# A change to a kernel

A Trainium2 kernel in raw Bass. Each change is traced through the code before it is run; then its result is given, and at the end why.

## The inputs

From the reference program:

~~~python
kernel_name = 'mk_adaln_ffn_d2_seqx_r4_2fdb32'
~~~

The reference program's inputs, by name, type and shape:

~~~text
x: float32 [64, 64, 512]
itok_B_1_198: int32 [64]
itok_B_0_6: int32 [64]
L0_cond_weights: float32 [200, 64, 64]
L0_ffn_gate_cp: float32 [8134]
L0_ffn_up_cp: float32 [8134]
L0_ffn_down_cp: float32 [8134]
L1_cond_W: float32 [512, 512]
L1_cond_A: float32 [8, 16, 512]
L1_cond_Bm: float32 [8, 512, 16]
L1_cond_scalings: float32 [8]
L1_ffn_gate_w: float32 [8, 512]
L1_ffn_gate_proj: float32 [8, 352, 512]
L1_ffn_up_proj: float32 [8, 352, 512]
L1_ffn_down_proj: float32 [8, 512, 352]
~~~

## The kernel

This version passes the check below. Parts that the changes do not touch are left out, as marked.

~~~python
from contextlib import ExitStack
import numpy as np
import concourse.bass as bass
from concourse import mybir
F32 = mybir.dt.float32
F32R = mybir.dt.float32r
I32 = mybir.dt.int32
U32 = mybir.dt.uint32
U8 = mybir.dt.uint8
ACT = mybir.ActivationFunctionType
ALU = mybir.AluOpType
AX = mybir.AxisListType
P = 128
BATCH, SEQ, D = 64, 64, 512
TOK = BATCH * SEQ
DK = D // P
INTER = 2048
IC = INTER // P
# ... lines 19 to 21 left out
TILE = 256
NT = TOK // TILE
SUB = TILE // P
INNER = 4
RING, LAG = 8, 3
GU_BANKS = 4
LTILE = 512
LNT = TOK // LTILE
LSUB = LTILE // P
NSUB = TOK // P
GROUPS = 8
GROUP = INTER // GROUPS
PIECES, POW = 5, 4
KNOTS, KNOT_W, KNOT_GAP, KNOT_STEP = 4, 18, 129, 16
NPOLY = PIECES * POW
NRAW = KNOTS * KNOT_W
NF = NPOLY + NRAW
# ... lines 39 to 44 left out
FC = 3
# ... lines 46 to 60 left out
def spline_constants():
# ... lines 62 to 75 left out
    mom = np.zeros((D, GROUPS, PIECES, POW))
    tabp = np.zeros((INTER, PIECES, POW, 4))
    tabr = np.zeros((INTER, KNOTS, KNOT_W, 5))
    for g in range(GROUPS):
        at = np.arange(g * GROUP, (g + 1) * GROUP)
# ... lines 81 to 134 left out
def index_constants():
    p = np.arange(P)
    tok = (np.arange(NSUB)[None] * P + p[:, None]).astype(np.float32)
    small = np.zeros((P, 128), np.float32)
# ... lines 139 to 148 left out
def view(ap, offset, dims):
    return bass.AP(tensor=ap.tensor, offset=ap.offset + offset, ap=[list(ap.ap[0])] + [list(d) for d in dims])
def build(nc, io):
# ... lines 152 to 167 left out
    with top:
        def alloc(stack):
            def sb(name, shape, dt=F32):
                return stack.enter_context(nc.sbuf_tensor(name, shape, dt))
# ... lines 172 to 174 left out
        psum = [top.enter_context(nc.psum_tensor(f"bank{i}", [P, 512], F32)) for i in range(8)]
        sb = alloc(top)
        ident = sb("ident", [P, P])
        small = sb("small", [P, 128])
# ... lines 179 to 181 left out
        idle = sb("idle", [P, 64])
        staging = sb("staging", [P, DK * D + 3 * D])
        x_both = sb("x_both", [P, 2, SUB, XW])
        x_in, x_res = x_both[:, 0], x_both[:, 1, :, 0:D]
# ... lines 186 to 189 left out
        def load_x(sp, t):
            sp.dma_start(x_in[:, :, 0:D], x_tiles[bass.ds(t, 1)].rearrange("a p s h -> p (a s) h")).then_inc(x_loaded, 16)
# ... lines 192 to 202 left out
        mom = sbm("mom", [P, DK, GROUPS * NPOLY])
# ... lines 204 to 206 left out
        prepare(nc, io, kc, alloc, sem, psum, ident, small, lower, ones, tok_ids, mom, cond_idx, gu_hi, gu_lo, down_hi, down_lo,
                cp_padded, down_natural, table_dram, z_dram, out, staging, x_in, load_x)
        first_ffn(nc, io, alloc, sem, psum, ident, small, idle, x_tiles, out_tiles, cond_rows, cond_idx, mom,
# ... lines 210 to 213 left out
        def load_expert(sp, e, wait):
# ... lines 215 to 222 left out
            for a in range(2):
                sp.dma_start(down[:, :, :, a, :], expert_down_dram[2 * e + a].rearrange("p (l f d) -> p l f d", l=2, f=FC)).then_inc(weights_loaded, 16)
# ... lines 225 to 237 left out
        layer_weights(nc, io, alloc, sem, psum, ident, small, w_hi, w_lo, a_hi, a_lo, adapter_scale, layer_tiles, x1, x1_loaded,
                      raw_w, raw_a, raw_b, raw_r, w_loaded, raw_loaded, x1_stored, split_stored)
        adapted_layer(nc, alloc, sem, psum, ident, small, idle, lower, ones, tok_ids, layer_tiles, z_tiles, x1, x1_loaded,
                      w_hi, w_lo, a_hi, a_lo, adapter_scale, chosen, table_dram, load_expert, staging, x_both, ctl, chosen_at, ctl_ready)
        layer.close()
        experts(nc, alloc, sem, psum, ident, small, idle, slots, weights_loaded, load_expert, table_dram, z_dram, out,
                ctl, chosen_at, ctl_ready)
def prepare(nc, io, kc, alloc, sem, psum, ident, small, lower, ones, tok_ids, mom, cond_idx, gu_hi, gu_lo, down_hi, down_lo,
            cp_padded, down_natural, table_dram, z_dram, out, staging, x_in, load_x):
    with ExitStack() as scope:
        sb = alloc(scope)
# ... lines 249 to 281 left out
        filled, before, drained = ([sem(f"piece_{n}{i}") for i in range(3)] for n in ("filled", "before", "drained"))
# ... lines 283 to 290 left out
        with nc.Block() as block:
            @block.sync
            def _(sp):
                sp.dma_start(view(rows_gu[:, :, :, :], 0, [[1, 8 * PIECE_D]]), kc["c_tabd"]).then_inc(tabd_loaded, 16)
# ... lines 295 to 300 left out
                for k in range(KNOTS):
# ... lines 302 to 304 left out
                    if k == 1:
                        sp.dma_start(mom[:, :, :].rearrange("p k n -> p (k n)"), kc["c_mom"].rearrange("p k n -> p (k n)")).then_inc(mom_loaded, 16)
# ... lines 307 to 343 left out
            def _(pe):
# ... lines 345 to 361 left out
                for n in range(16):
# ... lines 363 to 366 left out
                    nc.tensor.matmul(psum[2 * i + 1][:, :], powers_r[:, 2 * c + 1, :], coef_t[:, g, :],
                                     start=True, stop=True).then_inc(filled[i], 1)
# ... lines 369 to 378 left out
            def _(act):
# ... lines 380 to 392 left out
                act.dma_start(small[:, :], kc["c_small"]).then_inc(consts_loaded, 16)
# ... lines 394 to 400 left out
                nc.scalar.activation(ones_r, ones[0:1, :], ACT.Copy).then_inc(ones_ready, 1)
                act.wait_ge(powers_loaded, 16)
                nc.scalar.activation(powers_r[:, :, :], powers[:, :, :], ACT.Copy).then_inc(powers_done, 1)
                act.wait_ge(consts_loaded, 48)
                for n in range(16):
                    act.wait_ge(past_filled, n + 1)
                    nc.scalar.activation(past[:, n // 4, n % 4, :], psum[n % 4][:, :], ACT.Relu, bias=small[:, 5:6], scale=-1.0).then_inc(past_set, 1)
# ... lines 408 to 410 left out
                for g in range(T_USES):
                    act.wait_ge(t_filled[g % 2], g // 2 + 1)
                    nc.scalar.activation(coef_t[:, g, :], psum[6 + g % 2][:, :], ACT.Copy).then_inc(t_drained[g % 2], 1)
                for n in range(16):
                    i = n % 3
                    act.wait_ge(filled[i], n // 3 + 1)
                    nc.scalar.activation(place(n), psum[2 * i][:, :].rearrange("p (a b c) -> p a b c", a=4, c=4),
                                         ACT.Copy).then_inc(before[i], 1)
                def gu_highs(m):
                    for u in range(4 * m, 4 * m + 4):
                        act.wait_ge(gu_filled, u + 1)
                        nc.scalar.activation(gu_target(u)[0], psum[u][0:NF, :], ACT.Copy).then_inc(gu_high, 1)
                def down_highs(first, end):
                    for q in range(first, end):
                        nc.scalar.activation(down_hi[:, q, :], dense[:, q, :], ACT.Copy).then_inc(down_high, 1)
                gu_highs(0)
                act.wait_ge(gathered, 16 * IC)
# ... lines 428 to 432 left out
            def _(dve):
# ... lines 434 to 467 left out
                nc.vector.tensor_tensor(to[:, :, 3, :].bitcast(F32R), flat, to[:, :, 0, :], ALU.subtract).then_inc(parts_done, 1)
# ... lines 469 to 473 left out
                def pieces(m):
                    dve.wait_ge(win_loaded[m], 16 * IC)
# ... lines 476 to 510 left out
def layer_weights(nc, io, alloc, sem, psum, ident, small, w_hi, w_lo, a_hi, a_lo, adapter_scale, layer_tiles, x1, x1_loaded,
                  raw_w, raw_a, raw_b, raw_r, w_loaded, raw_loaded, x1_stored, split_stored):
    with ExitStack() as scope:
        sb = alloc(scope)
# ... lines 515 to 520 left out
        NB = 4
        filled = [sem(f"lw_filled{i}") for i in range(NB)]
        drained = [sem(f"lw_drained{i}") for i in range(NB)]
# ... lines 524 to 537 left out
        with nc.Block() as block:
            @block.sync
            def _(sp):
                sp.wait_ge(x1_stored, 16 * NT)
                sp.dma_start(x1[0][:, :, :], layer_tiles[0]).then_inc(x1_loaded[0], 16)
                sp.wait_ge(split_stored, 32 * NT)
            @block.tensor
            def _(pe):
                pe.wait_ge(w_loaded, 16)
                for u in range(USES):
# ... lines 548 to 552 left out
                    if u < A_USE:
                        for c in range(DK):
                            ins = nc.tensor.transpose(bank[:, c * P:(c + 1) * P], raw_w[:, c, (u - W_USE) * P:(u - W_USE + 1) * P], ident[:, :])
                    elif u == A_USE:
                        for c in range(DK):
                            ins = nc.tensor.transpose(bank[:, c * P:(c + 1) * P], raw_a[:, c * P:(c + 1) * P], ident[:, :])
                    elif u == RT_USE:
                        for c in range(DK):
                            ins = nc.tensor.transpose(bank[:, c * NE:(c + 1) * NE], raw_r[0:NE, c * P:(c + 1) * P], ident[0:NE, 0:NE])
                    elif u == B_USE:
                        for c in range(DK):
                            ins = nc.tensor.transpose(bank[:, c * P:(c + 1) * P],
                                                      raw_b[:, c * P:(c + 1) * P], ident[:, :])
# ... lines 566 to 574 left out
                    ins.then_inc(filled[i], 1)
            @block.scalar
            def _(act):
                act.dma_start(adapt_i[:, :], io["adapter"].rearrange("(a n) -> a n", a=1).to_broadcast([P, BATCH])).then_inc(ints_loaded, 16)
                act.dma_start(scale_all[:, :], io["scalings"].rearrange("(a n) -> a n", a=1).to_broadcast([P, NA])).then_inc(ints_loaded, 16)
                for u in range(USES):
                    act.wait_ge(filled[u % NB], u // NB + 1)
                    if u == RT_USE:
                        nc.scalar.activation(r_t[:, :, :].rearrange("p c e -> p (c e)"), psum[u % NB][:, 0:DK * NE], ACT.Copy).then_inc(rt_done, 1)
# ... lines 584 to 587 left out
                    nc.scalar.activation(hi, filled_part(u, w), ACT.Copy).then_inc(high_done, 1)
            @block.vector
            def _(dve):
# ... lines 591 to 597 left out
                for n, u in enumerate(u for u in range(USES) if u != RT_USE):
                    if u == A_USE:
                        dve.wait_ge(ints_loaded, 32)
                        link(nc.vector.tensor_copy(adapt_f[:, :], adapt_i[:, :]))
                        link(nc.vector.tensor_tensor(scale_pick[:, :], scale_all[:, :], small[:, 8:8 + NA], ALU.mult))
                        link(nc.vector.tensor_reduce(scale_own[:, :], scale_pick[:, :], AX.X, ALU.add))
                        link(nc.vector.tensor_scalar(adapter_scale[:, :], adapt_f[:, :], small[:, 1:2], scale_own[:, 0:1], ALU.is_equal, ALU.mult))
                    hi, lo, w = target(u)
                    dve.wait_ge(high_done, n + 1)
                    nc.vector.tensor_tensor(lo, filled_part(u, w), hi.bitcast(F32), ALU.subtract).then_inc(drained[u % NB], 1)
def first_ffn(nc, io, alloc, sem, psum, ident, small, idle, x_tiles, out_tiles, cond_rows, cond_idx, mom,
              x_in, x_res, x_loaded, x1_stored, split_stored, load_x, load_layer_weights, gu_hi, gu_lo, down_hi, down_lo, gate_up_dram, expert_down_dram):
    with ExitStack() as scope:
        sb = alloc(scope)
        x_t = sb("x_t", [P, D])
        cond_now = sb("cond_now", [P, SUB], I32)
        cond_w = sb("cond_w", [P, SUB, SEQ])
        pair = sb("pair", [P, SUB, 2, P], F32R)
        pair_hi, pair_lo = pair[:, :, 0, :], pair[:, :, 1, :]
# ... lines 617 to 623 stand in the diff
        split_gu = sb("split_gu", [P, 2, DK, FD], F32R)
        split_down = sb("split_down", [P, 2, FC, D // 2], F32R)
        GU, OUT, FEAT, PREP = list(range(GU_BANKS)), [4, 5], 6, 7
        filled = [sem(f"filled{i}") for i in range(8)]
        drained = [sem(f"drained{i}") for i in range(8)]
        res_loaded = sem("res_loaded")
        pads_set, now_set = sem("pads_set"), sem("now_set")
        cond_loaded, pair_high, pair_done = sem("cond_loaded"), sem("pair_high"), sem("pair_done")
        mom_high, raw_high, f_high, f_done = (sem(n) for n in ("mom_high", "raw_high", "f_high", "f_done"))
        raw_loaded, split_high = sem("raw_loaded"), sem("split_high")
# ... lines 634 to 652 stand in the diff
        assert NT == 2 * NE and len(PART_AT) == PARTS
        def part_rows(i):
# ... lines 655 to 660 stand in the diff
                elif has_last:
                    down(t - 1, IC + c - LAG)
                if has_last and c == LAG - 1:
                    add(t - 1)
                if has_next and c in PREP_AT:
                    prep(t + 1, *PREP_AT[c])
                if has_next and c in FEAT_AT:
                    features(t + 1, FEAT_AT[c])
                if c in PART_AT:
                    part(t, PART_AT[c])
# ... lines 671 to 680 stand in the diff
                schedule(t, True, True, chunk, down, add, prep, features, part)
            schedule(NT - 1, False, True, chunk, down, add, prep, features, part)
            for c in range(IC - LAG, IC):
                down(NT - 1, c)
            add(NT - 1)
        with nc.Block() as block:
            @block.sync
            def _(sp):
                def load_res(t):
                    sp.dma_start(x_res[:, :, :], x_tiles[bass.ds(t, 1)].rearrange("a p s h -> p (a s) h")).then_inc(res_loaded, 16)
                def store_x1(t):
                    for s in range(SUB):
# ... lines 693 to 699 stand in the diff
                    sp.wait_ge(x1_stored, 16 * (t + 1))
                down_halves = io["down_proj"].rearrange("e (a q p) f -> (e a) p q f", a=2, p=P)
                def load_part(t, name, e):
                    src = io[name][bass.ds(e, 1)]
                    sp.dma_start(raw_gu[:, 0:2, :], src[:, 0:2 * P, :].rearrange("a (c p) d -> p (a c) d", p=P)).then_inc(raw_loaded, 16)
                    sp.dma_start(raw_gu[0:REM, 2, :], src[:, 2 * P:FD, :].rearrange("a p d -> p (a d)")).then_inc(raw_loaded, 16)
                    sp.dma_start(raw_down[:, :, :], down_halves[bass.ds(t, 1)].rearrange("a p q f -> p (a q) f")).then_inc(raw_loaded, 16)
                def store_part(t):
                    sp.wait_ge(drained[PREP], use_part(t, PARTS - 1) + 2)
# ... lines 709 to 719 left out
                for first, end, name in ((1, NE - 1, "gate_proj"), (NE - 1, NT - 2, "up_proj")):
                    with sp.Fori(first, end) as t:
# ... lines 722 to 726 left out
                for t in (NT - 2, NT - 1):
# ... lines 728 to 730 left out
                    if t < NT - 1:
                        load_part(t + 1, "up_proj", t + 1 - NE)
                store_x1(NT - 1)
            @block.gpsimd
            def _(pool):
                nc.gpsimd.memset(x_in[:, :, D:XW], 0.0)
                nc.gpsimd.memset(pair[:, :, :, :].bitcast(F32), 0.0).then_inc(pads_set, 1)
                places = [0]
                def alone():
                    at = places[0]
                    places[0] += 1
                    nc.gpsimd.tensor_tensor(idle[:, at:at + 1], small[:, 0:1], small[:, 0:1], ALU.add)
                def gather_cond(t):
                    nc.gpsimd.tensor_copy(cond_now[:, :], cond_idx[:, bass.ds(SUB * t, SUB)]).then_inc(now_set, 1)
                    pool.wait_ge(now_set, t + 1)
                    alone()
                    for s in range(SUB):
                        nc.gpsimd.indirect_dma_start(cond_w[:, s, :], None, cond_rows,
                                                     bass.IndirectOffsetOnAxis(ap=cond_now[:, s:s + 1], axis=0)).then_inc(cond_loaded, 16)
                def features(t, g):
                    pool.wait_ge(f_high, GROUPS * t + g + 1)
# ... lines 752 to 757 stand in the diff
                        if gather and c == IC // 2:
                            pool.wait_ge(pair_done, t + 2)
                            alone()
                            gather_cond(t + 2)
                        if has_next and c in FEAT_AT:
                            features(t + 1, FEAT_AT[c])
# ... lines 764 to 772 stand in the diff
            @block.tensor
            def _(pe):
                def product(bank, lh, ll, rh, rl, last):
                    nc.tensor.matmul(bank, lh, rh, start=True, stop=False)
                    nc.tensor.matmul(bank, lh, rl, start=False, stop=False)
                    ins = nc.tensor.matmul(bank, ll, rh, start=False, stop=True)
                    if last is not None:
                        ins.then_inc(last, 1)
# ... lines 781 to 797 stand in the diff
                    for s in range(SUB):
                        at, both = psum[bank][0:NF, s * 2 * P:(s + 1) * 2 * P], pair[:, s, :, :].rearrange("p l n -> p (l n)")
                        nc.tensor.matmul(at, feat_hi[:, s, g, :], both, start=True, stop=False)
                        ins = nc.tensor.matmul(at[:, 0:P], feat_lo[:, s, g, :], pair_hi[:, s, :], start=False, stop=True)
                    ins.then_inc(filled[bank], 1)
                def chunk(t, c):
                    g, bank = c * P // GROUP, GU[c % GU_BANKS]
                    if c % (GROUP // P) == 0:
                        pe.wait_ge(f_done, GROUPS * t + g + 1)
                    pe.wait_ge(drained[bank], use_gu(t, c) + 1)
                    cols = slice(c * P, (c + 1) * P)
                    for m in range(2):
                        product(psum[bank][:, m * TILE:(m + 1) * TILE], gu_hi[:, m, cols], gu_lo[:, m, cols], f_hi[:, g, :], f_lo[:, g, :],
                                filled[bank] if m else None)
                def down(t, c):
                    pe.wait_ge(in_done, IC * t + c + 1)
                    for s in range(SUB):
# ... lines 815 to 819 left out
                        ins = nc.tensor.matmul(psum[bank][:, :], in_lo[:, c % RING, rows], down_hi[:, c, :], start=False, stop=(c == IC - 1))
                        if c == IC - 1:
                            ins.then_inc(filled[bank], 1)
                def part(t, i):
                    if i == 0:
                        pe.wait_ge(raw_loaded, 48 * (t + 1))
                    pe.wait_ge(drained[PREP], use_part(t, i) + 1)
                    if i < DK:
                        for f in range(FC):
                            rows = part_rows(f)
                            ins = nc.tensor.transpose(psum[PREP][:, f * P:f * P + rows], raw_gu[0:rows, f, i * P:(i + 1) * P], ident[0:rows, 0:rows])
                    else:
                        f = i - DK
                        rows = part_rows(f)
                        for q in range(2):
                            ins = nc.tensor.transpose(psum[PREP][0:rows, q * P:(q + 1) * P], raw_down[:, q, f * P:f * P + rows], ident[:, :])
                    ins.then_inc(filled[PREP], 1)
                steps(pe, chunk, down, nothing, prep, features, part)
            @block.scalar
            def _(act):
                def pairs(t):
                    act.wait_ge(cond_loaded, 16 * SUB * (t + 1))
                    for half in range(2):
                        rows = slice(64 * half, 64 * half + 64)
                        ins = nc.scalar.activation(pair_hi[rows, :, rows], cond_w[rows, :, :], ACT.Copy)
                    ins.then_inc(pair_high, 1)
# ... lines 846 to 860 stand in the diff
                def features(t, g):
                    act.wait_ge(drained[feat_bank(t, g)], use_feat(t, g) + 2)
                    nc.scalar.activation(f_hi[:, g, :], f_sum[g % 2][:, :], ACT.Copy).then_inc(f_high, 1)
                def chunk(t, c):
                    bank = GU[c % GU_BANKS]
                    act.wait_ge(filled[bank], use_gu(t, c) + 1)
                    nc.scalar.activation(silu[c % GU_BANKS][:, :], psum[bank][:, 0:TILE], ACT.Silu).then_inc(silu_done, 1)
                def part(t, i):
                    if i == 0 and not (isinstance(t, int) and t == 0):
                        act.wait_ge(split_stored, 32 * t)
                    act.wait_ge(filled[PREP], use_part(t, i) + 1)
                    if i < DK:
                        nc.scalar.activation(split_gu[:, 0, i, :], psum[PREP][:, 0:FD], ACT.Copy).then_inc(split_high, 1)
# ... lines 874 to 879 stand in the diff
            def _(dve):
                for i in range(8):
                    nc.vector.nop().then_inc(drained[i], 1)
                def pairs(t):
                    dve.wait_ge(pair_high, t + 1)
                    for half in range(2):
                        rows = slice(64 * half, 64 * half + 64)
                        ins = nc.vector.tensor_tensor(pair_lo[rows, :, rows], cond_w[rows, :, :], pair_hi[rows, :, rows].bitcast(F32), ALU.subtract)
                    ins.then_inc(pair_done, 1)
                def prep(t, s, moments):
                    if not moments:
                        if s == 0 and not first_tile(t):
                            pairs(t)
                        dve.wait_ge(raw_high, SUB * t + s + 1)
                        raw = view(x_in[:, :, :], s * XW, [[KNOT_STEP, GROUPS], [KNOT_GAP, KNOTS], [1, KNOT_W]])
                        part = lambda f: f[:, s, :, NPOLY:NF].rearrange("p g (k w) -> p g k w", k=KNOTS)
# ... lines 896 to 903 stand in the diff
                    bank = feat_bank(t, g)
                    dve.wait_ge(filled[bank], use_feat(t, g) + 1)
                    if not (first_tile(t) and g < 2):
                        dve.wait_ge(f_done, GROUPS * t + g - 1)
                    nc.vector.tensor_reduce(f_sum[g % 2][:, :].rearrange("p (s n) -> p s n", s=SUB),
                                            view(psum[bank][0:NF, :], 0, [[2 * P, SUB], [1, P], [P, 2]]), AX.X, ALU.add).then_inc(drained[bank], 1)
                def high_inner(t, c):
                    dve.wait_ge(drained[GU[c % GU_BANKS]], use_gu(t, c) + 2)
                    nc.vector.tensor_copy(in_hi[:, c % RING, :], inner[c % INNER][:, :]).then_inc(in_high, 1)
                def chunk(t, c):
                    bank = GU[c % GU_BANKS]
                    dve.wait_ge(silu_done, IC * t + c + 1)
                    if not isinstance(t, int) or t > 0 or c >= INNER:
                        dve.wait_ge(in_done, IC * t + c - INNER + 1)
                    nc.vector.tensor_tensor(inner[c % INNER][:, :], silu[c % GU_BANKS][:, :], psum[bank][:, TILE:2 * TILE],
                                            ALU.mult).then_inc(drained[bank], 1)
                    high_inner(t, c)
                def add(t):
                    dve.wait_ge(res_loaded, 16 * (t + 1))
                    for s in range(SUB):
                        dve.wait_ge(filled[OUT[s]], t + 1)
                        nc.vector.tensor_tensor(x_res[:, s, :], psum[OUT[s]][:, :], x_res[:, s, :], ALU.add).then_inc(drained[OUT[s]], 1)
                def part(t, i):
                    dve.wait_ge(split_high, PARTS * t + i + 1)
                    if i < DK:
                        nc.vector.tensor_tensor(split_gu[:, 1, i, :], psum[PREP][:, 0:FD], split_gu[:, 0, i, :].bitcast(F32),
                                                ALU.subtract).then_inc(drained[PREP], 1)
                    else:
                        rows = part_rows(i - DK)
                        nc.vector.tensor_tensor(split_down[0:rows, 1, i - DK, :], psum[PREP][0:rows, 0:D // 2],
                                                split_down[0:rows, 0, i - DK, :].bitcast(F32), ALU.subtract).then_inc(drained[PREP], 1)
                nc.vector.memset(split_down[REM:P, :, FC - 1, :].bitcast(F32), 0.0)
                dve.wait_ge(pads_set, 1)
                steps(dve, chunk, nothing, add, prep, features, part)
def adapted_layer(nc, alloc, sem, psum, ident, small, idle, lower, ones, tok_ids, layer_tiles, z_tiles, x1, x1_loaded,
                  w_hi, w_lo, a_hi, a_lo, adapter_scale, chosen, table_dram, load_expert, staging, x_both, ctl, chosen_at, ctl_ready):
    with ExitStack() as scope:
        sb = alloc(scope)
# ... lines 942 to 945 left out
        z_out = [view(place, 0, [[WIDE, LSUB], [1, WIDE]]) for place in (staging[:, :], x_both[:, :, :, :])]
        top1, top2, at = sb("top1", [P, LSUB]), sb("top2", [P, LSUB]), sb("at", [P, LSUB])
        below, masked, *picked, both, pos = (view(staging[:, :], LSUB * WIDE + i * LSUB * NE, [[NE, LSUB], [1, NE]]) for i in range(6))
# ... lines 949 to 952 left out
        def spare(*shape):
            free[0] -= int(np.prod(shape))
            assert free[0] >= taken
            return view(staging[:, :], free[0], [[int(np.prod(shape[i + 1:])), n] for i, n in enumerate(shape)])
# ... lines 957 to 960 left out
        past_end, past_blocks = (view(staging[:, :], i * COLS * (NE - 1), [[NE - 1, COLS], [1, NE - 1]]) for i in range(2))
        place_step, counted = sem("place_step"), sem("counted")
        X1T, XA, RANKS, Z = [0, 1], 2, 3, [[4, 5], [6, 7]]
        filled = [sem(f"al_filled{i}") for i in range(8)]
        drained = [sem(f"al_drained{i}") for i in range(8)]
# ... lines 966 to 981 left out
        with nc.Block() as block:
            @block.sync
            def _(sp):
                def body(t, n, b, has_next, first):
                    if has_next:
                        if not (first and b == 0):
                            sp.wait_ge(filled[X1T[1]], use(t, LSUB - 1) - LSUB // 2 + 1)
                        sp.dma_start(x1[1 - b][:, :, :], layer_tiles[bass.ds(t + 1, 1)].rearrange("a p s h -> p (a s) h")).then_inc(x1_loaded[1 - b], 16)
                    if first:
                        load_expert(sp, b, False)
# ... lines 992 to 996 left out
            def _(pool):
                def body(t, n, b, has_next, first):
                    if not (first and b == 0):
                        pool.wait_ge(idle_done, t)
                    pool.wait_ge(entries_ready, t + 1)
                    nc.gpsimd.tensor_tensor(idle[:, 0:1], small[:, 0:1], small[:, 0:1], ALU.add).then_inc(idle_done, 1)
                    for k in range(2):
                        for s in range(LSUB):
                            nc.gpsimd.indirect_dma_start(table_dram, bass.IndirectOffsetOnAxis(ap=row_i[:, k, s:s + 1], axis=0),
                                                         entry[:, s, k, :], None).then_inc(entries_stored, 16)
# ... lines 1007 to 1009 left out
            def _(pe):
                def transpose(t, n, b, s):
                    if s == 0:
                        pe.wait_ge(x1_loaded[b], 16 * (n + 1))
                    bank = X1T[s % 2]
                    pe.wait_ge(drained[bank], use(t, s) + 1)
                    for k in range(DK):
                        ins = nc.tensor.transpose(psum[bank][:, k * P:(k + 1) * P], x1[b][:, s, k * P:(k + 1) * P], ident[:, :])
                    ins.then_inc(filled[bank], 1)
                def ranks(t):
                    pe.wait_ge(both_ready, t + 1)
                    nc.tensor.matmul(psum[RANKS][:, 0:LSUB * NE], lower[:, :], both[:, :, :].rearrange("p s e -> p (s e)"), start=True, stop=False)
                    nc.tensor.matmul(psum[RANKS][:, 0:LSUB * NE], ones[:, :], chosen[:, 0:LSUB, :].rearrange("p s e -> p (s e)"),
                                     start=False, stop=True).then_inc(filled[RANKS], 1)
                def body(t, n, b, has_next, first):
                    for s in (LSUB - 2, LSUB - 1):
                        pe.wait_ge(drained[X1T[s % 2]], use(t, s) + 2)
                    hi, lo = x1t_hi[b], x1t_lo[b]
                    pe.wait_ge(drained[XA], t + 1)
                    for k in range(DK):
                        nc.tensor.matmul(psum[XA][:, :], a_hi[:, k, :], hi[:, k, :], start=(k == 0), stop=False)
                        nc.tensor.matmul(psum[XA][:, :], a_hi[:, k, :], lo[:, k, :], start=False, stop=False)
                        ins = nc.tensor.matmul(psum[XA][:, :], a_lo[:, k, :], hi[:, k, :], start=False, stop=(k == DK - 1))
                    ins.then_inc(filled[XA], 1)
                    def product(s, half, chunks):
                        bank, rows = Z[s % 2][half], slice(s * P, (s + 1) * P)
                        if 0 in chunks:
                            pe.wait_ge(drained[bank], use(t, s) + 1)
                        for k in chunks:
                            x_high, x_low = (hi[:, k, rows], lo[:, k, rows]) if k < DK else (xa_hi[:, rows], xa_lo[:, rows])
                            for i, (x, w) in enumerate(((x_high, w_hi), (x_high, w_lo), (x_low, w_hi))):
                                last = k == DK and i == 2
                                ins = nc.tensor.matmul(psum[bank][:, 0:HALFW], x, w[:, k, half * HALFW:(half + 1) * HALFW],
                                                       start=(k == 0 and i == 0), stop=last)
                        if DK in chunks:
                            ins.then_inc(filled[bank], 1)
                    for s in range(2):
                        if has_next:
                            transpose(t + 1, n + b, 1 - b, s)
                        product(s, 1, range(DK))
                    pe.wait_ge(xa_done, t + 1)
                    for s in range(2):
                        product(s, 1, [DK])
                    for s in range(2, LSUB):
                        if has_next:
                            transpose(t + 1, n + b, 1 - b, s)
                        product(s, 1, range(DK + 1))
                    for s in range(LSUB):
                        product(s, 0, range(DK + 1))
                        if s == LSUB - 2:
                            ranks(t)
# ... lines 1061 to 1065 left out
            def _(act):
                def transpose(t, b, s):
                    act.wait_ge(filled[X1T[s % 2]], use(t, s) + 1)
                    nc.scalar.activation(x1t_hi[b][:, :, s * P:(s + 1) * P], psum[X1T[s % 2]][:, :].rearrange("p (k n) -> p k n", k=DK),
                                         ACT.Copy).then_inc(x1t_high, 1)
# ... lines 1071 to 1073 left out
                def body(t, n, b, has_next, first):
                    act.wait_ge(drained[XA], t + 2)
                    nc.scalar.activation(xa_hi[:, :], xa[:, :], ACT.Copy).then_inc(xa_high, 1)
                    def copy(s, half):
                        bank = Z[s % 2][half]
                        act.wait_ge(filled[bank], use(t, s) + 1)
                        nc.scalar.activation(z_out[b][:, s, half * HALFW:(half + 1) * HALFW], psum[bank][:, 0:HALFW], ACT.Copy).then_inc(drained[bank], 1)
                    if has_next:
                        transpose(t + 1, 1 - b, 0)
                        transpose(t + 1, 1 - b, 1)
                    if not first:
                        act.wait_ge(z_stored[b], 16 * n)
                    copy(0, 1)
                    copy(1, 1)
                    for s in range(2, LSUB):
                        if has_next:
                            transpose(t + 1, 1 - b, s)
                        copy(s, 1)
                    for s in range(LSUB):
                        copy(s, 0)
                        if s == LSUB - 2:
                            shares(t)
                    for bank in (*Z[0], *Z[1]):
                        act.wait_ge(drained[bank], use(t, LSUB - 1) + 2)
                    act.dma_start(z_tiles[bass.ds(t, 1)].rearrange("a p s h -> p (a s) h"), z_out[b][:, :, 0:D]).then_inc(z_stored[b], 16)
# ... lines 1099 to 1102 left out
            def _(dve):
# ... lines 1104 to 1107 left out
                def transpose(t, b, s):
                    cols = slice(s * P, (s + 1) * P)
                    dve.wait_ge(x1t_high, LSUB * t + s + 1)
                    nc.vector.tensor_tensor(x1t_lo[b][:, :, cols], psum[X1T[s % 2]][:, :].rearrange("p (k n) -> p k n", k=DK),
                                            x1t_hi[b][:, :, cols].bitcast(F32), ALU.subtract).then_inc(drained[X1T[s % 2]], 1)
# ... lines 1113 to 1125 left out
                def choose(t, b):
# ... lines 1127 to 1133 left out
                    nc.vector.tensor_tensor(gap[:, :], top2[:, :], top1[:, :], ALU.subtract).then_inc(gap_ready, 1)
# ... lines 1135 to 1140 left out
                def enter(t, first):
                    links[0] = FIRST_LINKS
                    dve.wait_ge(filled[RANKS], t + 1)
# ... lines 1144 to 1158 left out
                def body(t, n, b, has_next, first):
                    dve.wait_ge(filled[XA], t + 1)
                    batches = LTILE // SEQ
                    own = adapter_scale[:, bass.ds(batches * t, batches)]
                    nc.vector.tensor_tensor(xa[:, :].rearrange("p (b c) -> p b c", b=batches), psum[XA][:, :].rearrange("p (b c) -> p b c", b=batches),
                                            own.rearrange("p (b c) -> p b c", c=1).to_broadcast([P, batches, SEQ]), ALU.mult).then_inc(drained[XA], 1)
                    dve.wait_ge(xa_high, t + 1)
                    nc.vector.tensor_tensor(xa_lo[:, :], xa[:, :], xa_hi[:, :].bitcast(F32), ALU.subtract).then_inc(xa_done, 1)
                    for s in range(LSUB):
                        if has_next:
                            transpose(t + 1, 1 - b, s)
                    choose(t, b)
                    enter(t, first and b == 0)
# ... lines 1172 to 1213 left out
def experts(nc, alloc, sem, psum, ident, small, idle, slots, weights_loaded, load_expert, table_dram, z_dram, out,
            ctl, chosen_at, ctl_ready):
    with ExitStack() as scope:
        sb = alloc(scope)
# ... lines 1218 to 1227 left out
        ZT, GATE, UP, HT, OUT, SORTED = 0, 1, 2, 3, [4, 5], 7
        filled = [sem(f"ex_filled{i}") for i in range(6)]
        drained = [sem(f"ex_drained{i}") for i in range(6)]
# ... lines 1231 to 1233 left out
        with nc.Block() as block:
            @block.sync
            def _(sp):
# ... lines 1237 to 1241 left out
                for e in range(SLOTS, NE):
                    end = 2 * COLS + e - SLOTS
                    blocks = sp.value_load(ctl[0:1, end:end + 1], min_val=1, max_val=BLOCKS)
                    sp.wait_ge(filled[HT], blocks + 1)
                    load_expert(sp, e, True)
            @block.gpsimd
            def _(pool):
# ... lines 1249 to 1251 left out
                def alone():
                    at = places[0]
# ... lines 1254 to 1272 left out
                def body(j, n, b, more, first):
                    set_scatter(j - 1, 1 - b)
                    if more:
                        pool.wait_ge(filled[ZT], j + 1)
                        alone()
                        gather(j + 2, b)
                    scatter(j - 1, n - 1 + b, 1 - b, first)
                gather(0, 0)
                gather(1, 1)
                pool.wait_ge(filled[ZT], 1)
# ... lines 1283 to 1294 left out
            def _(pe):
# ... lines 1296 to 1303 left out
                def transpose_z(j, n, b):
# ... lines 1305 to 1308 left out
                    ins.then_inc(filled[ZT], 1)
                def gate_up(j, slot):
                    pe.wait_ge(drained[ZT], j + 2)
                    for bank, high, low in ((GATE, GH, GL), (UP, UH, UL)):
# ... lines 1313 to 1319 left out
                        ins.then_inc(filled[bank], 1)
                def transpose_h(j):
# ... lines 1322 to 1325 left out
                    ins.then_inc(filled[HT], 1)
                def down(j, n, b, slot):
# ... lines 1328 to 1335 left out
                    ins.then_inc(filled[OUT[b]], 1)
# ... lines 1337 to 1343 left out
                def body(j, n, b):
                    transpose_h(j - 1)
                    now = slot_of(j)
                    wait_weights(j)
                    gate_up(j, now)
                    transpose_z(j + 1, n + b, 1 - b)
                    down(j - 1, n - 1 + b, 1 - b, slot_of(j - 1))
# ... lines 1351 to 1361 left out
            def _(act):
                def high_h(j):
                    act.wait_ge(filled[HT], j + 1)
                    nc.scalar.activation(ht_hi[:, :, :].rearrange("p f n -> p (f n)"), psum[HT][:, 0:FP], ACT.Copy).then_inc(ht_high, 1)
                def gate(j):
                    act.wait_ge(filled[GATE], j + 1)
                    act.wait_ge(drained[UP], j + 1)
                    nc.scalar.activation(silu_g[:, :], psum[GATE][:, 0:FD], ACT.Silu).then_inc(drained[GATE], 1)
                def high_z(j):
                    act.wait_ge(filled[ZT], j + 1)
                    nc.scalar.activation(zt_hi[:, :, :].rearrange("p k n -> p (k n)"), psum[ZT][:, :], ACT.Copy).then_inc(zt_high, 1)
# ... lines 1373 to 1381 left out
            def _(dve):
# ... lines 1383 to 1388 left out
                def low_z(j):
                    dve.wait_ge(zt_high, j + 1)
                    nc.vector.tensor_tensor(zt_lo[:, :, :].rearrange("p k n -> p (k n)"), psum[ZT][:, :],
                                            zt_hi[:, :, :].rearrange("p k n -> p (k n)").bitcast(F32), ALU.subtract).then_inc(drained[ZT], 1)
                def low_h(j):
                    dve.wait_ge(ht_high, j + 1)
                    nc.vector.tensor_tensor(ht_lo[:, :, :].rearrange("p f n -> p (f n)"), psum[HT][:, 0:FP],
                                            ht_hi[:, :, :].rearrange("p f n -> p (f n)").bitcast(F32), ALU.subtract).then_inc(drained[HT], 1)
                def multiply(j):
                    dve.wait_ge(drained[GATE], j + 2)
                    dve.wait_ge(filled[UP], j + 1)
                    nc.vector.tensor_tensor(hid[:, 0:FD], silu_g[:, :], psum[UP][:, 0:FD], ALU.mult).then_inc(drained[UP], 1)
                def weigh(j, n, b, first):
                    dve.wait_ge(filled[OUT[b]], n + 1)
# ... lines 1403 to 1406 left out
                def body(j, n, b, first):
                    low_h(j - 1)
                    multiply(j)
                    low_z(j + 1)
                    weigh(j - 1, n - 1 + b, 1 - b, first)
# ... lines 1412 to 1438 left out
~~~

## The check

Each version is built for the chip and then run in the instruction-level simulator with its race detector on. The run must end, and the outputs must be finite and agree with the reference within bounds. A version can fail by a data race, a semaphore race, a deadlock, NaN or inf, wrong values, a read of memory that it has not written, or a refusal by the build. The simulator fills memory that was never written with NaN and refuses most reads of bytes that still belong to an earlier tile.

## Change 1, to the kernel above

~~~diff
--- before.py
+++ after.py
@@ -617,7 +617,9 @@
         feat_hi, feat_lo = sb("feat_hi", [P, SUB, GROUPS, NF], F32R), sb("feat_lo", [P, SUB, GROUPS, NF], F32R)
         f_sum = [sb(f"f_sum{b}", [NF, TILE]) for b in range(2)]
         f_hi, f_lo = sb("f_hi", [NF, GROUPS, TILE], F32R), sb("f_lo", [NF, GROUPS, TILE], F32R)
-        silu = [sb(f"silu{b}", [P, TILE]) for b in range(GU_BANKS)]
+        silu_all = sb("silu_all", [P, GU_BANKS, TILE])
+        silu = [silu_all[:, b, :] for b in range(GU_BANKS)]
+        x_t_first = view(silu_all[:, :, :], 0, [[1, D]])
         inner = [sb(f"inner{b}", [P, TILE]) for b in range(INNER)]
         in_hi, in_lo = sb("in_hi", [P, RING, TILE], F32R), sb("in_lo", [P, RING, TILE], F32R)
         raw_gu, raw_down = sb("raw_gu", [P, FC, D]), sb("raw_down", [P, 2, FD])
@@ -634,19 +636,28 @@
         silu_done, in_high, in_done = sem("silu_done"), sem("in_high"), sem("in_done")
         def first_tile(t):
             return isinstance(t, int) and t == 0
+        PREPS, PARTS, FIRST_PREPS = 2 * SUB, DK + FC, 2
+        FIRST_FEATS = GROUPS - GU_BANKS
         def feat_bank(t, g):
-            return GU[g % GU_BANKS] if first_tile(t) else FEAT
+            return GU[g] if first_tile(t) and g < GU_BANKS else FEAT
         def use_feat(t, g):
-            return g // GU_BANKS if first_tile(t) else GROUPS * (t - 1) + g
+            if first_tile(t):
+                return 0 if g < GU_BANKS else FIRST_PREPS + g - GU_BANKS
+            return FIRST_PREPS + FIRST_FEATS + GROUPS * (t - 1) + g
         def use_gu(t, c):
-            return GROUPS // GU_BANKS + IC // GU_BANKS * t + c // GU_BANKS
-        PREPS, PARTS = 2 * SUB, DK + FC
+            return 1 + IC // GU_BANKS * t + c // GU_BANKS
+        def prep_bank(t, s):
+            return FEAT if first_tile(t) and s else PREP
+        def x_turned(t, s):
+            return x_t_first if first_tile(t) and s else x_t
         def use_prep(t, s, moments):
-            at = 2 * s + moments
-            return at if first_tile(t) else (PREPS + PARTS) * (t - 1) + PREPS + at
+            return moments if first_tile(t) else (PREPS + PARTS) * (t - 1) + FIRST_PREPS + 2 * s + moments
         def use_part(t, i):
-            at = PREPS if isinstance(t, int) and t == NT - 1 else 2 * PREPS
+            at = FIRST_PREPS if isinstance(t, int) and t == NT - 1 else FIRST_PREPS + PREPS
             return (PREPS + PARTS) * t + at + i
+        def wait_prepared(eng, t):
+            for s in range(SUB) if first_tile(t) else [SUB - 1]:
+                eng.wait_ge(drained[prep_bank(t, s)], use_prep(t, s, 1) + 2)
         PREP_AT = {2 * i: (i // 2, i % 2) for i in range(2 * SUB)}
         FEAT_AT = {IC - GROUPS + g: g for g in range(GROUPS)}
         PART_AT = {7: 0, 8: 1, 9: 2, 11: 3, 12: 4, 13: 5, 14: 6}
@@ -655,6 +666,8 @@
             return P if i < FC - 1 else REM
         def schedule(t, has_next, has_last, chunk, down, add, prep, features, part):
             for c in range(IC):
+                if first_tile(t) and c < FIRST_FEATS:
+                    features(t, GU_BANKS + c)
                 chunk(t, c)
                 if c >= LAG:
                     down(t, c - LAG)
@@ -671,10 +684,10 @@
         def nothing(*_):
             pass
         def steps(eng, chunk, down, add, prep, features, part):
-            for s in range(SUB):
-                prep(0, s, 0)
-                prep(0, s, 1)
-            for g in range(GROUPS):
+            for moments in range(2):
+                for s in range(SUB):
+                    prep(0, s, moments)
+            for g in range(GU_BANKS):
                 features(0, g)
             schedule(0, True, False, chunk, down, add, prep, features, part)
             with eng.Fori(1, NT - 1) as t:
@@ -693,7 +706,7 @@
                         sp.wait_ge(drained[OUT[s]], t + 2)
                     sp.dma_start(out_tiles[bass.ds(t, 1)].rearrange("a p s h -> p (a s) h"), x_res[:, :, :]).then_inc(x1_stored, 16)
                 def next_x(t):
-                    sp.wait_ge(drained[PREP], use_prep(t, SUB - 1, 1) + 2)
+                    wait_prepared(sp, t)
                     load_x(sp, t + 1)
                 def last_x1(t):
                     store_x1(t)
@@ -752,6 +765,8 @@
                     nc.gpsimd.tensor_tensor(f_lo[:, g, :], f_sum[g % 2][:, :], f_hi[:, g, :].bitcast(F32), ALU.subtract).then_inc(f_done, 1)
                 def body(t, gather, has_next):
                     for c in range(IC):
+                        if first_tile(t) and c < FIRST_FEATS:
+                            features(t, GU_BANKS + c)
                         pool.wait_ge(in_high, IC * t + c + 1)
                         nc.gpsimd.tensor_tensor(in_lo[:, c % RING, :], inner[c % INNER][:, :], in_hi[:, c % RING, :].bitcast(F32),
                                                 ALU.subtract).then_inc(in_done, 1)
@@ -764,9 +779,10 @@
                 gather_cond(0)
                 pool.wait_ge(pair_done, 1)
                 gather_cond(1)
-                for g in range(GROUPS):
+                for g in range(GU_BANKS):
                     features(0, g)
-                with pool.Fori(0, NT - 1) as t:
+                body(0, True, True)
+                with pool.Fori(1, NT - 1) as t:
                     body(t, True, True)
                 body(NT - 1, False, False)
                 pool.wait_ge(cond_loaded, 16 * SUB * (NT + 1))
@@ -781,17 +797,18 @@
                 def prep(t, s, moments):
                     if not moments and s == 0:
                         pe.wait_ge(x_loaded, 16 * (t + 1))
-                    pe.wait_ge(drained[PREP], use_prep(t, s, moments) + 1)
+                    bank = prep_bank(t, s)
+                    pe.wait_ge(drained[bank], use_prep(t, s, moments) + 1)
                     for k in range(DK):
                         if moments:
-                            ins = nc.tensor.matmul(psum[PREP][:, 0:GROUPS * NPOLY], x_t[:, k * P:(k + 1) * P], mom[:, k, :],
+                            ins = nc.tensor.matmul(psum[bank][:, 0:GROUPS * NPOLY], x_turned(t, s)[:, k * P:(k + 1) * P], mom[:, k, :],
                                                    start=(k == 0), stop=(k == DK - 1))
                         else:
-                            ins = nc.tensor.transpose(psum[PREP][:, k * P:(k + 1) * P], x_in[:, s, k * P:(k + 1) * P], ident[:, :])
-                    ins.then_inc(filled[PREP], 1)
+                            ins = nc.tensor.transpose(psum[bank][:, k * P:(k + 1) * P], x_in[:, s, k * P:(k + 1) * P], ident[:, :])
+                    ins.then_inc(filled[bank], 1)
                 def features(t, g):
                     if g == 0:
-                        pe.wait_ge(drained[PREP], use_prep(t, SUB - 1, 1) + 2)
+                        wait_prepared(pe, t)
                         pe.wait_ge(pair_done, t + 1)
                     bank = feat_bank(t, g)
                     pe.wait_ge(drained[bank], use_feat(t, g) + 1)
@@ -846,15 +863,16 @@
                 def raw(s):
                     return view(x_in[:, :, :], s * XW, [[KNOT_STEP, GROUPS], [KNOT_GAP, KNOTS], [1, KNOT_W]])
                 def prep(t, s, moments):
-                    act.wait_ge(filled[PREP], use_prep(t, s, moments) + 1)
+                    bank = prep_bank(t, s)
+                    act.wait_ge(filled[bank], use_prep(t, s, moments) + 1)
                     if not moments:
                         if s == 0 and not first_tile(t):
                             pairs(t)
-                        nc.scalar.activation(x_t[:, :], psum[PREP][:, :], ACT.Copy).then_inc(drained[PREP], 1)
+                        nc.scalar.activation(x_turned(t, s)[:, :], psum[bank][:, :], ACT.Copy).then_inc(drained[bank], 1)
                         nc.scalar.activation(feat_hi[:, s, :, NPOLY:NF].rearrange("p g (k w) -> p g k w", k=KNOTS), raw(s),
                                              ACT.Copy).then_inc(raw_high, 1)
                     else:
-                        nc.scalar.activation(feat_hi[:, s, :, 0:NPOLY], psum[PREP][:, 0:GROUPS * NPOLY].rearrange("p (g n) -> p g n", g=GROUPS),
+                        nc.scalar.activation(feat_hi[:, s, :, 0:NPOLY], psum[bank][:, 0:GROUPS * NPOLY].rearrange("p (g n) -> p g n", g=GROUPS),
                                              ACT.Copy).then_inc(mom_high, 1)
                         if s == SUB - 1 and first_tile(t):
                             pairs(t)
@@ -874,6 +892,7 @@
                     else:
                         rows = part_rows(i - DK)
                         nc.scalar.activation(split_down[0:rows, 0, i - DK, :], psum[PREP][0:rows, 0:D // 2], ACT.Copy).then_inc(split_high, 1)
+                nc.scalar.activation(idle[:, 63:64], small[:, 0:1], ACT.Silu)
                 act.wait_ge(pads_set, 1)
                 steps(act, chunk, nothing, nothing, prep, features, part)
             @block.vector
@@ -896,8 +915,8 @@
                         nc.vector.tensor_tensor(part(feat_lo), raw, part(feat_hi).bitcast(F32), ALU.subtract)
                     else:
                         dve.wait_ge(mom_high, SUB * t + s + 1)
-                        nc.vector.tensor_tensor(feat_lo[:, s, :, 0:NPOLY], psum[PREP][:, 0:GROUPS * NPOLY].rearrange("p (g n) -> p g n", g=GROUPS),
-                                                feat_hi[:, s, :, 0:NPOLY].bitcast(F32), ALU.subtract).then_inc(drained[PREP], 1)
+                        nc.vector.tensor_tensor(feat_lo[:, s, :, 0:NPOLY], psum[prep_bank(t, s)][:, 0:GROUPS * NPOLY].rearrange("p (g n) -> p g n", g=GROUPS),
+                                                feat_hi[:, s, :, 0:NPOLY].bitcast(F32), ALU.subtract).then_inc(drained[prep_bank(t, s)], 1)
                         if s == SUB - 1 and first_tile(t):
                             pairs(t)
                 def features(t, g):
~~~

### Trace

1. The hunks in order.
- 617: the four `silu` tiles become slices of `silu_all` [P, 4, 256]; `x_t_first` is its first 512 columns, so it aliases `silu[0]` and `silu[1]`.
- 634: `feat_bank`, `use_feat`, `use_gu`, `use_prep` and `use_part` are renumbered; tile 0 with s=1 prepares in bank FEAT (6); `wait_prepared` is new.
- 655: `schedule` runs `features(0, 4+c)` at c = 0..3.
- 671: the prologue runs prep with moments as the outer loop, then features g = 0..3 only.
- 693: the x load waits through `wait_prepared`.
- 752 and 764: Pool runs `features(0, 4+c)` in a static `body(0)`, and its loop starts at 1.
- 781: PE prep uses `prep_bank` and `x_turned`.
- 846: the same on ScalarE.
- 874: a warm-up Silu writes `idle[:, 63:64]`.
- 896: VectorE moments read `prep_bank`.

2. Silu alias. The sizes are equal: 4·256 fp32 before and after. Can `silu[0]` be written while `x_t_first` is still read? The reader is PE `prep(0,1,1)`. The writer is ScalarE `chunk(0,0)`, after `act.wait_ge(filled[bank], use_gu(t, c) + 1)` = 2 on bank 0. PE raises that to 2 only in its own `chunk(0,0)`, after those matmuls, and the Trainium skill states that MATMULs start and complete in program order. Closed. The view covers [1, 512], within 1024 columns.

3. Counts on GU banks. A nop gives `drained` = 1. `features(0,g)` for g<4 is use 0, and VectorE raises it to 2. `use_gu(0,0)` = 1, so PE waits for 2. Chunk 4 is use 2 and waits for 3, reached after chunk 0's multiply. Tile 1, c=0: use 5, wait 6; by then nop + 1 + 4 = 6. Tile 15, c=15: use 1+60+3 = 64, consistent. Closed.

4. Counts on FEAT. `prep(0,1,0)` and `prep(0,1,1)` are uses 0 and 1; `features(0,4..7)` are 2..5; `features(1,0)` is 2+4+0 = 6; `features(15,7)` is 6+112+7 = 125. Every use has one drain: ScalarE for the transpose, VectorE otherwise. Closed.

5. Counts on PREP. Tile 0, s=0: uses 0, 1. `prep(1,·)`: 2..5. `part(0,·)`: 6..12. `prep(2,·)`: 13..16. `part(1,0)` = 11+6 = 17. `part(14,6)` = 154+6+6 = 166; `part(15,0)` = 165+2 = 167. Contiguous, so closed.

6. Prologue handoffs. PE `prep(0,0,1)` waits `drained[7]` ≥ 2, which is ScalarE's copy to `x_t`; `prep(0,1,1)` waits `drained[6]` ≥ 2, the copy to `x_t_first`. VectorE waits `raw_high` 1, 2 and then `mom_high` 1, 2; ScalarE increments in the same order. PE `features(0,0)` waits `drained[7]` ≥ 3, `drained[6]` ≥ 3 and `pair_done` ≥ 1. Closed for g = 0..3.

7. Does the split of features hang? VectorE `features(0,4)` needs `filled[6]` ≥ 3 and `f_done` ≥ 3; Pool supplies `f_done` 1..4 before `body(0)`. At c=1, g=5 needs `f_done` ≥ 4, already there. At c=2, g=6 needs `f_done` ≥ 5, from Pool's features(0,4) at the start of its c=0. `chunk(0,8)` is the first to use g=4, waiting `f_done` ≥ 5. No cycle appears.

8. The late features read `feat_hi`, `feat_lo` and `pair`. Who next overwrites these? `PREP_AT = {2 * i: (i // 2, i % 2) ...}` is unchanged: c=0→(0,0), 2→(0,1), 4→(1,0), 6→(1,1). Inside `schedule(0, True, False, ...)` PE therefore issues:
- c=0: features(0,4), chunk(0,0), prep(1,0,0);
- c=1: features(0,5), chunk(0,1);
- c=2: features(0,6), chunk(0,2), prep(1,0,1);
- c=3: features(0,7), chunk(0,3), down(0,0).
So tile 1's preparation begins before three of tile 0's feature products are issued.

9. ScalarE at `prep(1,0,0)`: `act.wait_ge(filled[bank], use_prep(t, s, moments) + 1)` = `filled[7]` ≥ 3, met when PE finishes the transposes at c=0. It then calls `pairs(1)`, whose `act.wait_ge(cond_loaded, 16 * SUB * (t + 1))` = 64 is met by `gather_cond(1)`, issued by Pool before its features. It writes `pair_hi[rows, :, rows]` and afterwards `feat_hi[:, s, :, NPOLY:NF]` for s=0 and every g, 5, 6 and 7 included.

10. PE at `features(0,5)` reads `feat_hi[:, s, g, :]` against `pair[:, s, :, :]` and `pair_hi[:, s, :]`. Its wait is `drained[6]` ≥ `use_feat(0,5)+1` = 4, met by VectorE's reduction of g=4. Does anything put this read before ScalarE's write? ScalarE's earlier waits are `drained[6]` ≥ 4 for g=4, from `use_feat(0,4)+2`, then `filled[0]` ≥ 2 and `filled[7]` ≥ 3. All are satisfied by PE work issued before features(0,5). None of these waits covers `filled[6]` of g=5. The access pair is unordered.

11. Could a later x load provide the order? `next_x(0)` waits `drained[7]` ≥ 3 and `drained[6]` ≥ 3, both from the prologue. Even if an omitted line delayed the load, PE would stall at prep(1,0,0), ahead of features(0,5) in its own queue, so the read would still come after the event that releases ScalarE. No omitted sync-queue line can close this pair.

12. VectorE has the same fault. `prep(1,0,0)` calls `pairs(1)`, writing `pair_lo` after `pair_high` ≥ 2, and then writes the raw part of `feat_lo` after `raw_high` ≥ 3. Neither wait follows features(0,5..7). With the old prologue all eight feature products preceded PE's prep(1,0,0), so `filled[7]` covered these reads; moving g = 5..7 past it removes that cover. At c=2, `prep(1,0,1)` also writes the moment part of `feat_hi` for s=0 beside features(0,7).

13. Steady tiles. In tile t≥1, features(t+1, ·) run at c = 8..15 and prep(t+2, 0, 0) at c=0 of the next trip, after them on PE. Closed there; the fault belongs to tile 0 alone.

14. Remaining places. Pool `body(0)` at c=8 waits `pair_done` ≥ 2 and gathers tile 2, as the loop did. The warm-up Silu writes an SBUF column from `small`; the column indices counted by `alone()` stay few, far below 63. Both operands are legal for ScalarE.

15. Weighing. The counters and the alias agree. The unordered pair of steps 9 and 10 exists whatever the timing: ScalarE's writes of `pair_hi` and `feat_hi` for tile 1 against PE's reads for features(0,5..7). Depending on timing tile 0 could also mix in tile 1's conditioning and give wrong values, but the race itself comes first. No hang or build refusal is met before it. The forecast is a data race in SBUF during the first chunks of tile 0.

Verdict before the run: it fails with a data race (chance of passing: 4 in 100).

### Result

The version failed with a data race.

~~~text
RaceCondition: Single-core race (core 0)
WRITE(pair) without proper synchronization with prior op READ(pair) which is PE instruction #143, but this WRITE is only synchronized with PE instructions through #142.
Prior Instruction I-1326 :  PE Matmult wait:S[drained6]>=4 out=[dt.float32@bank6_set:[[512, 92], [1, 256]]] in=[dt.float32r@pair_set:[[512, 128], [1, 256]], dt.float32r@feat_hi_set+460:[[1472, 128], [1, 92]]] start_tensor_calc=True stop_tensor_calc=False tile_size=(128, 128) tile_position=(0, 0) 
Current Instruction I-2380 : ACT Activation wait:S[cond_loaded]>=64 out=[dt.float32r@pair_set:[[512, 64], [256, 2], [1, 64]]] in=[dt.float32@cond_w_set:[[128, 64], [1, 128]], 0, 1, 0] func=ActivationFunctionType.Copy 
~~~

## Trying a fix

Steps 9, 10 and 12 found it: PE #143, waiting `drained6`>=4, is the first matmul of `features(0,5)`; the ACT write, waiting `cond_loaded`>=64, is `pairs(1)`, covered only through #142. Tile 1's preparation must start after `features(0,7)`.

~~~diff
--- before.py
+++ after.py
@@ -660,4 +660,5 @@
                 eng.wait_ge(drained[prep_bank(t, s)], use_prep(t, s, 1) + 2)
         PREP_AT = {2 * i: (i // 2, i % 2) for i in range(2 * SUB)}
+        FIRST_PREP_AT = {FIRST_FEATS - 1 + i: at for i, at in enumerate(PREP_AT.values())}
         FEAT_AT = {IC - GROUPS + g: g for g in range(GROUPS)}
         PART_AT = {7: 0, 8: 1, 9: 2, 11: 3, 12: 4, 13: 5, 14: 6}
@@ -666,4 +667,5 @@
             return P if i < FC - 1 else REM
         def schedule(t, has_next, has_last, chunk, down, add, prep, features, part):
+            prep_at = FIRST_PREP_AT if first_tile(t) else PREP_AT
             for c in range(IC):
                 if first_tile(t) and c < FIRST_FEATS:
@@ -676,6 +678,6 @@
                 if has_last and c == LAG - 1:
                     add(t - 1)
-                if has_next and c in PREP_AT:
-                    prep(t + 1, *PREP_AT[c])
+                if has_next and c in prep_at:
+                    prep(t + 1, *prep_at[c])
                 if has_next and c in FEAT_AT:
                     features(t + 1, FEAT_AT[c])
~~~

Tile 1's four preparations move to c = 3, 4, 5, 6, after PE issues `features(0,7)`; `filled[7]` >= 3 then covers every old read of `pair`, `feat_hi` and `feat_lo`. They still precede `part(0,0)` at 7 and `features(1,0)` at 8, so PREP uses 2 to 6 keep their order. No wait cycle appears and no space is added. The remaining risk is a second fault hidden in the new prologue or left-out sync lines. Chance of passing: 88 in 100.

The patched version passed the check.

The pass confirms the new order in the simulator; the patched version was not run on a chip. It cures the fault. It gives up the preparation overlap at c = 0 to 2. "Tile 1's preparation must start after `features(0,7)`" is too strong: its transposes read only `x_in` and `ident`, so only the writes of `pair`, `feat_hi` and `feat_lo` must come after that read. A ScalarE wait for the `filled[FEAT]` of `features(0,7)` ahead of `pairs(1)` at c = 0 would not do: VectorE would wait there in its own `pairs(1)` for `pair_high`, and so would not reach `features(0,5)`, whose drain PE's `features(0,6)` waits for. This follows from the printed code and was not run.

## Why change 1 failed

The rule comes from the message and the code: a write by one engine over data that another engine reads must be ordered after the last read of the old data, here by a wait for a count that a PE matmul or transpose raises at or after that read. In the passing kernel all eight feature groups stood in the prologue, ahead of `schedule`, so the transposes' count also covered those reads. A chip could be harmed too: the Trainium skill's overview says that engines run in parallel and synchronize only through semaphores. Whether the timing would expose it was not run.

The trace in hindsight. Steps 8 to 10 decided it and hold: PE's issue order, ScalarE's waits, and the conclusion "The access pair is unordered."

Step 12's further writes to `pair_lo`, `feat_lo` and `feat_hi` have the same cause. The patched version still makes them, but orders them, because all of tile 1's preparation follows `features(0,7)`. The pass also supports the counters and the `silu` alias of steps 2 to 7 in the simulator.

Step 14's "stay few, far below 63" can be recounted from the printed Pool code of `first_ffn`. `gather_cond(0)` and `gather_cond(1)` call `alone()` once each, and `body(0, True, True)` and the loop's body twice each, so it takes six columns, 0 to 5.

To carry over. When reads are moved later in an engine's queue, here from a prologue into trips that also prepare the next tile, list the issue order again and check that the wait guarding each overwrite is raised after the last moved read, not after an earlier instruction of the same engine.
